# Adaptive-layer-norm transformer block: causal rotary attention and dequantized gated feed-forward

A Trainium2 kernel in Tile, and a series of changes to it. Each change is traced through the code, then its result is given.

The kernel walks 32 units (batch, head group, head), each with eight query tiles. TensorE computes scores into PSUM, VectorE scales and masks them while reducing the negated maximum, ScalarE exponentiates them, and `turned` transposes them by 32×32 VectorE blocks followed by DMAs into `pTs`. Work for the previous and next unit (`values`, `project_out`, `project_qk`, `project_v`) and for the layer norms and feed-forward weights is interleaved by the trip index `i`. SBUF pools hold a fixed number of slots per tag, `ps_mm` has four one-bank slots and `ps_sc` two two-bank slots. Tracked reads, writes and slot releases order the engines.

## The inputs

The reference program's inputs, by name, type and shape:

~~~text
L0_attn_x: float32 [2, 1024, 256]
L0_attn_Wq: float32 [256, 2048]
L0_attn_bq: float32 [2048]
L0_attn_Wk: float32 [256, 2048]
L0_attn_bk: float32 [2048]
L0_attn_Wv: float32 [256, 2048]
L0_attn_bv: float32 [2048]
L0_attn_Wo: float32 [2048, 256]
L0_attn_bo: float32 [256]
L0_ffn_wq_gate: int32 [704, 256]
L0_ffn_s_gate: float32 [704]
L0_ffn_wq_up: int32 [704, 256]
L0_ffn_s_up: float32 [704]
L0_ffn_wq_down: int32 [256, 704]
L0_ffn_s_down: float32 [256]
L0_c: float32 [2, 256]
L0_wmod: float32 [256, 1536]
~~~

## The kernel

This version passes the check below.

~~~python
from contextlib import ExitStack
import numpy as np
import concourse.bass as bass
import concourse.tile as tile
from concourse import mybir
from concourse.bass import ts
from concourse.masks import make_identity
from concourse._compat import with_exitstack
F32 = mybir.dt.float32
I32 = mybir.dt.int32
AF = mybir.ActivationFunctionType
ALU = mybir.AluOpType
PSUM = bass.MemoryType.PSUM
P = 128
B, S, D = 2, 1024, 256
H, DH = 16, 128
HID = 704
NT = S // P
KC = D // P
HG = 2
NG = H // HG
NF = (HID + P - 1) // P
QB = 512
NB = S // QB
EPS = 1e-5
ZERO_POINT = 128.0
SCALE = DH ** -0.5
MASKED = -1e37
FLT_MAX = float(np.finfo(np.float32).max)
@with_exitstack
def adaln_block(ctx: ExitStack, tc: tile.TileContext, a, cos_d, sin_d, out):
    nc = tc.nc
    pool = lambda name, bufs, **k: ctx.enter_context(tc.tile_pool(name=name, bufs=bufs, **k))
    const = pool("const", 1)
    small = pool("small", 6)
    xnp = pool("xn", 4)
    fpool = pool("f", 2)
    ps_mm = pool("ps_mm", 4, space=PSUM)
    ps_sc = pool("ps_sc", 2, space=PSUM)
    x = [const.tile([P, NT, D], F32, name=f"x{b}") for b in range(B)]
    x_d = a["L0_attn_x"]
    rows = const.tile([66, P], F32, name="rows")
    nc.gpsimd.memset(rows, 0.0)
    R_BQ, R_BK, R_BV, R_C, R_SD, R_SG, R_SU = 0, 16, 32, 48, 52, 54, 60
    def load_x(b, eng):
        for q in range(4):
            eng.dma_start(
                x[b][:, 2 * q : 2 * q + 2, :],
                x_d[b, 2 * q * P : (2 * q + 2) * P, :].rearrange("(t p) d -> p t d", p=P),
            )
    load_x(0, nc.sync)
    for r, name in ((R_BQ, "L0_attn_bq"), (R_BK, "L0_attn_bk"), (R_BV, "L0_attn_bv")):
        nc.scalar.dma_start(rows[r : r + H, :], a[name].rearrange("(h p) -> h p", p=P))
    nc.scalar.dma_start(rows[R_C : R_C + 4, :], a["L0_c"].rearrange("b (k p) -> (b k) p", p=P))
    nc.scalar.dma_start(rows[R_SD : R_SD + 2, :], a["L0_ffn_s_down"].rearrange("(k p) -> k p", p=P))
    full = (HID // P) * P
    for r, name in ((R_SG, "L0_ffn_s_gate"), (R_SU, "L0_ffn_s_up")):
        nc.scalar.dma_start(rows[r : r + NF - 1, :], a[name][:full].rearrange("(k p) -> k p", p=P))
        nc.scalar.dma_start(
            rows[r + NF - 1 : r + NF, : HID - full],
            a[name][full:].rearrange("(k p) -> k p", k=1),
        )
    ident = const.tile([P, P], F32, name="ident")
    make_identity(nc, ident)
    mask = const.tile([P, NT, P], F32, name="mask")
    nc.gpsimd.memset(mask, 0.0)
    nc.gpsimd.affine_select(
        out=mask[:, NT - 1, :],
        in_=mask[:, NT - 1, :],
        compare_op=ALU.is_ge,
        fill=MASKED,
        base=0,
        pattern=[[-1, P]],
        channel_multiplier=1,
    )
    eps_t = const.tile([P, 1], F32, name="eps_t")
    nc.gpsimd.memset(eps_t, EPS)
    ones = const.tile([P, P], F32, name="ones")
    nc.gpsimd.memset(ones, 1.0)
    cols = const.tile([P, 66], F32, name="cols")
    modT = const.tile([P, 4, KC, B], F32, name="modT")
    gate = {
        (n, b): const.tile([P, D], F32, name=f"g{n}{b}") for n in ("a", "b") for b in range(B)
    }
    bo_bc = const.tile([P, D], F32, name="bo_bc")
    nc.scalar.dma_start(bo_bc, a["L0_attn_bo"].rearrange("(o d) -> o d", o=1).to_broadcast([P, D]))
    bvacc = const.tile([P, D], F32, name="bvacc")
    nc.gpsimd.memset(bvacc, 0.0)
    wmod = fpool.tile([P, KC, 6 * D], F32, tag="f", name="wmod")
    for k in range(KC):
        nc.scalar.dma_start(wmod[:, k, :], a["L0_wmod"][k * P : (k + 1) * P, :])
    pt = ps_mm.tile([P, 512], F32, tag="mm", name="pt_cols")
    nc.tensor.transpose(pt[:, :66], rows, ident[:66, :66])
    nc.vector.tensor_copy(cols, pt[:, :66])
    sc = const.tile([P, B, KC], F32, name="sc")
    nc.scalar.activation(sc.rearrange("p b k -> p (b k)"), cols[:, R_C : R_C + 4], AF.Silu)
    sc_bc = fpool.tile([P, B, KC, P], F32, tag="f", name="sc_bc")
    for b in range(B):
        for k in range(KC):
            nc.vector.tensor_scalar(sc_bc[:, b, k, :], ones, sc[:, b, k : k + 1], None, ALU.mult)
    pm = ps_mm.tile([P, 512], F32, tag="mm", name="pm")
    for n, m in enumerate((0, 1, 3, 4)):
        for f in range(KC):
            at = (n * KC + f) * B
            for k in range(KC):
                nc.tensor.matmul(
                    pm[:, at : at + B],
                    wmod[:, k, m * D + f * P : m * D + (f + 1) * P],
                    sc[:, :, k],
                    start=(k == 0),
                    stop=(k == KC - 1),
                )
    nc.vector.tensor_copy(modT.rearrange("p n f b -> p (n f b)"), pm[:, : 4 * KC * B])
    for n in (1, 3):
        nc.vector.tensor_scalar(modT[:, n], modT[:, n], 1.0, None, ALU.add)
    for n, m in (("a", 2), ("b", 5)):
        for b in range(B):
            pg = ps_mm.tile([P, 512], F32, tag="mm", name=f"pg_{n}{b}")
            for k in range(KC):
                nc.tensor.matmul(
                    pg[:, :D],
                    sc_bc[:, b, k, :],
                    wmod[:, k, m * D : (m + 1) * D],
                    start=(k == 0),
                    stop=(k == KC - 1),
                )
            sgn = xnp.tile([P, D], F32, tag="xn", name=f"sgn_{n}{b}")
            nc.vector.tensor_scalar(sgn, pg[:, :D], 0.0, 2.0, ALU.is_ge, ALU.mult)
            mag = xnp.tile([P, D], F32, tag="xn", name=f"mag_{n}{b}")
            nc.vector.tensor_scalar(mag, pg[:, :D], -1.0, None, ALU.mult)
            nc.vector.scalar_tensor_tensor(mag, pg[:, :D], 0.25, mag, ALU.max, ALU.max)
            nc.vector.scalar_tensor_tensor(gate[n, b], sgn, -1.0, mag, ALU.add, ALU.mult)
    hpool = pool("hT", 1)
    wpool = pool("w", 2)
    vpool = pool("v", 2)
    qkpool = pool("qk", 2)
    rot = pool("rot", 2)
    ppool = pool("p", 3)
    ptpool = pool("pT", 1)
    opool = pool("attnT", 2)
    h2pool = pool("h2", 1)
    cos_t = hpool.tile([P, S], F32, name="cos_t")
    sin_t = hpool.tile([P, S], F32, name="sin_t")
    stats = {}
    def ln_stats(b, name):
        mv = small.tile([P, NT, 2], F32, tag="mv", name=f"mv_{name}{b}", bufs=2)
        for t in range(NT):
            st = small.tile([P, 6], F32, tag="st", name=f"st_{name}{b}_{t}")
            nc.vector.bn_stats(st, x[b][:, t, :])
            nc.vector.bn_aggr(mv[:, t, :], st)
        rstd = small.tile([P, NT], F32, tag="rstd", name=f"rstd_{name}{b}", bufs=2)
        nc.scalar.activation(rstd, mv[:, :, 1], AF.Sqrt, bias=eps_t)
        nc.vector.reciprocal(rstd, rstd)
        stats[b, name] = mv, rstd
    xns = {}
    def ln_scale(b, name, blk):
        mv, rstd = stats[b, name]
        for t in range(4 * blk, 4 * blk + 4):
            xn = xnp.tile([P, D], F32, tag="xn", name=f"xn_{name}{b}_{t}")
            nc.vector.tensor_scalar(
                xn, x[b][:, t, :], mv[:, t, 0:1], rstd[:, t : t + 1], ALU.subtract, ALU.mult
            )
            xns[b, name, t] = xn
    def ln_turn(b, name, blk, which, dest):
        for f in range(KC):
            pt = ps_mm.tile([P, 512], F32, tag="mm", name=f"ptx_{name}{b}_{blk}_{f}")
            for j in range(4):
                nc.tensor.transpose(
                    pt[:, ts(j, P)], xns[b, name, 4 * blk + j][:, ts(f, P)], ident
                )
            nc.vector.tensor_scalar(
                dest[:, f, :],
                pt,
                modT[:, which + 1, f, b : b + 1],
                modT[:, which, f, b : b + 1],
                ALU.mult,
                ALU.add,
            )
    wT = {n: const.tile([P, KC, HID], F32, name=f"w{n}T") for n in ("gate", "up")}
    wdT = [const.tile([P, NF, D], F32, name=f"wdT{b}") for b in range(B)]
    deqs = {}
    def ffn_weight_load(n, r_s):
        raw = fpool.tile([P, NF, D], I32, tag="f", name=f"raw_{n}")
        src = a[f"L0_ffn_wq_{n}"]
        nc.scalar.dma_start(raw[:, : NF - 1, :], src[:full].rearrange("(c p) d -> p c d", p=P))
        nc.scalar.dma_start(raw[: HID - full, NF - 1, :], src[full:])
        deq = fpool.tile([P, NF, D], F32, tag="f", name=f"deq_{n}")
        for c in range(NF):
            m = min(P, HID - c * P)
            nc.gpsimd.tensor_scalar(
                deq[:m, c, :],
                raw[:m, c, :],
                -ZERO_POINT,
                cols[:m, r_s + c : r_s + c + 1],
                ALU.add,
                ALU.mult,
            )
        deqs[n] = deq
    def ffn_weight_turn(n, k):
        for c0, c1 in ((0, 4), (4, NF)):
            pt = ps_mm.tile([P, 512], F32, tag="mm", name=f"ptw_{n}{k}{c0}")
            for c in range(c0, c1):
                m = min(P, HID - c * P)
                nc.tensor.transpose(
                    pt[:, (c - c0) * P : (c - c0) * P + m], deqs[n][:m, c, ts(k, P)], ident[:m, :m]
                )
            w = min(c1 * P, HID) - c0 * P
            nc.scalar.copy(wT[n][:, k, c0 * P : c0 * P + w], pt[:, :w])
    def ffn_down_load():
        raw = fpool.tile([P, KC, HID], I32, tag="f", name="raw_down")
        nc.scalar.dma_start(raw, a["L0_ffn_wq_down"].rearrange("(k p) h -> p k h", p=P))
        deq = fpool.tile([P, KC, NF * P], F32, tag="f", name="deq_down")
        nc.gpsimd.memset(deq[:, :, HID:], 0.0)
        for k in range(KC):
            nc.gpsimd.tensor_scalar(
                deq[:, k, :HID],
                raw[:, k, :],
                -ZERO_POINT,
                cols[:, R_SD + k : R_SD + k + 1],
                ALU.add,
                ALU.mult,
            )
        deqs["down"] = deq
    def ffn_down_turn(c0):
        pt = ps_mm.tile([P, 512], F32, tag="mm", name=f"ptw_down{c0}")
        for c in range(c0, c0 + 2):
            for k in range(KC):
                nc.tensor.transpose(
                    pt[:, (c - c0) * D + k * P : (c - c0) * D + (k + 1) * P],
                    deqs["down"][:, k, ts(c, P)],
                    ident,
                )
        for b in range(B):
            nc.vector.tensor_tensor(
                wdT[b][:, c0 : c0 + 2, :],
                pt.rearrange("p (c d) -> p c d", c=2),
                gate["b", b].unsqueeze(1).to_broadcast([P, 2, D]),
                ALU.mult,
            )
    hT = {}
    def load_proj(b, g):
        w = {}
        for n in ("q", "k", "v"):
            t = wpool.tile([P, KC, HG * DH], F32, tag=f"w{n}", name=f"w{n}_{b}{g}")
            nc.sync.dma_start(
                t, a[f"L0_attn_W{n}"][:, ts(g, HG * DH)].rearrange("(k p) n -> p k n", p=P)
            )
            w[n] = t
        weights[b, g] = w
    def load_out(b, g):
        t = wpool.tile([P, HG, D], F32, tag="wo", name=f"wo_{b}{g}")
        nc.sync.dma_start(
            t, a["L0_attn_Wo"][ts(g, HG * DH), :].rearrange("(h p) d -> p h d", p=P)
        )
        if b == 0:
            for h in range(HG):
                c = R_BV + g * HG + h
                bw = small.tile([P, D], F32, tag="bw", name=f"bw_{g}{h}", bufs=2)
                nc.gpsimd.tensor_scalar(bw, t[:, h, :], cols[:, c : c + 1], None, ALU.mult)
                nc.gpsimd.tensor_tensor(bvacc, bvacc, bw, ALU.add)
        for h in range(HG):
            nc.gpsimd.tensor_tensor(t[:, h, :], t[:, h, :], gate["a", b], ALU.mult)
        weights[b, g]["o"] = t
    gbo = {}
    def bias_row():
        pb = ps_mm.tile([P, 512], F32, tag="mm", name="pbias")
        nc.tensor.matmul(pb[:, :D], ones, bvacc, start=True, stop=True)
        nc.vector.tensor_tensor(bo_bc, pb[:, :D], bo_bc, ALU.add)
        for b in range(B):
            gbo[b] = const.tile([P, D], F32, name=f"gbo{b}")
            nc.gpsimd.tensor_tensor(gbo[b], gate["a", b], bo_bc, ALU.mult)
    def add_bias(b, t):
        nc.gpsimd.tensor_tensor(x[b][:, t, :], x[b][:, t, :], gbo[b], ALU.add)
    vs, qks, outs, dens, rdens, probs, pTs = {}, {}, {}, {}, {}, {}, {}
    weights = {}
    def project_v(b, g, t):
        if t == 0:
            vs[b, g] = vpool.tile([P, NT, HG * DH], F32, tag="v", name=f"v_{b}{g}")
        pv = ps_mm.tile([P, 512], F32, tag="mm", name=f"pv_{b}{g}{t}")
        for j in range(2):
            n, r = divmod(t + j, QB // P)
            for k in range(KC):
                nc.tensor.matmul(
                    pv[:, ts(j, HG * DH)],
                    hT[b, n][:, k, ts(r, P)],
                    weights[b, g]["v"][:, k, :],
                    start=(k == 0),
                    stop=(k == KC - 1),
                )
        nc.scalar.copy(vs[b, g][:, t : t + 2, :].rearrange("p t d -> p (t d)"), pv)
    def project_qk(u, s, n):
        b, g, h = u
        head = g * HG + h
        if n == 0:
            qks[u, s] = qkpool.tile([P, S], F32, tag=f"{s}T", name=f"{s}T_{b}{g}{h}")
        dst = qks[u, s]
        pq = ps_mm.tile([P, 512], F32, tag="mm", name=f"p{s}_{b}{g}{h}{n}")
        for k in range(KC):
            nc.tensor.matmul(
                pq,
                weights[b, g][s][:, k, ts(h, DH)],
                hT[b, n][:, k, :],
                start=(k == 0),
                stop=(k == KC - 1),
            )
        c = (R_BQ if s == "q" else R_BK) + head
        sl, half = ts(n, QB), DH // 2
        r1 = rot.tile([P, QB], F32, tag="r1", name=f"r1_{s}{b}{g}{h}{n}")
        for to, of in ((slice(0, half), slice(half, DH)), (slice(half, DH), slice(0, half))):
            nc.vector.scalar_tensor_tensor(
                r1[to], pq[of], cols[of, c : c + 1], sin_t[of, sl], ALU.add, ALU.mult
            )
        nc.vector.scalar_tensor_tensor(
            dst[:, sl], pq, cols[:, c : c + 1], cos_t[:, sl], ALU.add, ALU.mult
        )
        nc.gpsimd.tensor_tensor(dst[:, sl], dst[:, sl], r1, ALU.add)
    def score(u, i):
        b, g, h = u
        tag = f"{b}{g}{h}{i}"
        qT, kT = qks[u, "q"], qks[u, "k"]
        L = (i + 1) * P
        if i == 0:
            dens[u] = small.tile([P, NT], F32, tag="den", name=f"den_{tag}", bufs=2)
            rdens[u] = small.tile([P, NT], F32, tag="rden", name=f"rden_{tag}", bufs=2)
        ps = ps_sc.tile([P, S], F32, tag="sc", name=f"ps_{tag}")
        for c in range(0, L, 512):
            e = min(L, c + 512)
            nc.tensor.matmul(ps[:, c:e], qT[:, ts(i, P)], kT[:, c:e], start=True, stop=True)
        nmax = small.tile([P, 1], F32, tag="nmax", name=f"nmax_{tag}")
        nc.vector.tensor_tensor_reduce(
            ps[:, :L],
            ps[:, :L],
            mask[:, NT - 1 - i :, :].rearrange("p t k -> p (t k)"),
            -SCALE,
            FLT_MAX,
            ALU.add,
            ALU.min,
            nmax,
        )
        return ps, nmax
    def expo(u, i, ps, nmax):
        b, g, h = u
        tag = f"{b}{g}{h}{i}"
        L = (i + 1) * P
        p = ppool.tile([P, S], F32, tag="p", name=f"p_{tag}")
        nc.scalar.activation(
            p[:, :L], ps[:, :L], AF.Exp, bias=nmax, scale=-1.0, accum_out=dens[u][:, i : i + 1]
        )
        probs[u, i] = p
    t32 = [const.tile([P, 4 * 2 * NT * 32], F32, name=f"t32_{j}") for j in range(2)]
    for t in t32:
        nc.gpsimd.memset(t, 0.0)
    turns = [0]
    def turned(u, i):
        b, g, h = u
        blk = i // 4
        KT = 4 * (blk + 1)
        J = 4 if blk == 0 else 2
        t = t32[turns[0] % 2].rearrange("p (c j k b) -> p c j k b", c=4, j=J, k=KT)
        p = probs.pop((u, i))
        nc.vector.transpose(
            t[:, :, i % J, : i + 1, :].rearrange("p c k b -> p k c b"),
            p[:, : (i + 1) * P].rearrange("p (k c a) -> p k c a", c=4, a=32),
        )
        if i % 4 == 0:
            pTs[u, blk] = ptpool.tile(
                [P, 4, 4, KT, 32], F32, tag=f"pT{blk}", name=f"pT_{b}{g}{h}{blk}"
            )
        if i % J < J - 1:
            return
        at = i % 4 + 1 - J
        for c in range(4):
            for r in range(4):
                nc.sync.dma_start(
                    pTs[u, blk][32 * c : 32 * c + 32, r, at : at + J], t[32 * r : 32 * r + 32, c]
                )
        turns[0] += 1
    pos = {}
    def values(u, blk, k0, k1):
        b, g, h = u
        if blk == 0 and k0 == 0:
            outs[u] = opool.tile([P, S], F32, tag="o", name=f"o_{b}{g}{h}")
        if k0 == 0:
            pos[u, blk] = ps_mm.tile([P, 512], F32, tag="mm", name=f"po_{b}{g}{h}{blk}")
        po = pos[u, blk]
        last = 4 * blk + 3
        pT = pTs[u, blk].rearrange("p r i k b -> p i r k b")
        for k in range(k0, k1):
            off = max(0, k - 4 * blk)
            nc.tensor.matmul(
                po[:, off * P :],
                vs[b, g][:, k, ts(h, DH)],
                pT[:, off:, :, k, :],
                start=(k == 0),
                stop=(k == last),
            )
        if k1 == last + 1:
            nc.scalar.copy(outs[u][:, ts(blk, QB)], po)
    def project_out(u, t):
        b, g, h = u
        if t % 4 == 0:
            nc.vector.reciprocal(rdens[u][:, t : t + 4], dens[u][:, t : t + 4])
        py = ps_mm.tile([P, 512], F32, tag="mm", name=f"py_{b}{g}{h}{t}")
        nc.tensor.matmul(
            py[:, :D], outs[u][:, ts(t, P)], weights[b, g]["o"][:, h, :], start=True, stop=True
        )
        nc.vector.scalar_tensor_tensor(
            x[b][:, t, :], py[:, :D], rdens[u][:, t : t + 1], x[b][:, t, :], ALU.mult, ALU.add
        )
    h2s, gTs = {}, {}
    def new_h2(b, blk):
        where, tag = (hpool, f"hT{blk}") if b else (h2pool, f"h2{blk}")
        h2s[b, blk] = where.tile([P, KC, QB], F32, tag=tag, name=f"h2_{b}{blk}")
        return h2s[b, blk]
    def hidden(b, blk, c):
        if c == 0:
            gTs[b, blk] = fpool.tile([P, NF, QB], F32, tag="f", name=f"gT_{b}{blk}")
        m = min(P, HID - c * P)
        pg = ps_sc.tile([P, S], F32, tag="sc", name=f"pgu_{b}{blk}{c}")
        for j, n in enumerate(("gate", "up")):
            for k in range(KC):
                nc.tensor.matmul(
                    pg[:m, ts(j, QB)],
                    wT[n][:, k, c * P : c * P + m],
                    h2s[b, blk][:, k, :],
                    start=(k == 0),
                    stop=(k == KC - 1),
                )
        sg = ppool.tile([P, QB], F32, tag="p", name=f"sg_{b}{blk}{c}")
        nc.scalar.activation(sg[:m], pg[:m, :QB], AF.Silu)
        nc.vector.tensor_tensor(gTs[b, blk][:m, c, :], sg[:m], pg[:m, QB:], ALU.mult)
    def down(b, blk, j):
        t = blk * 4 + j
        pd = ps_mm.tile([P, 512], F32, tag="mm", name=f"pd_{b}{t}")
        for c in range(NF):
            m = min(P, HID - c * P)
            nc.tensor.matmul(
                pd[:, :D],
                gTs[b, blk][:m, c, ts(j, P)],
                wdT[b][:m, c, :],
                start=(c == 0),
                stop=(c == NF - 1),
            )
        yo = rot.tile([P, D], F32, tag="r1", name=f"yo_{b}{t}")
        nc.vector.tensor_tensor(yo, pd[:, :D], x[b][:, t, :], ALU.add)
        nc.sync.dma_start(out[b, ts(t, P), :], yo)
    units = [(b, g, h) for b in range(B) for g in range(NG) for h in range(HG)]
    N = len(units)
    def extras(n, i):
        if n == 3 and i == 2:
            ffn_weight_load("gate", R_SG)
        if n == 4 and i in (1, 5):
            ffn_weight_turn("gate", i // 4)
        if n == 5 and i == 2:
            ffn_weight_load("up", R_SU)
        if n == 6 and i in (1, 5):
            ffn_weight_turn("up", i // 4)
        if n == 7 and i == 2:
            ffn_down_load()
        if n == 8 and i in (1, 3, 5):
            ffn_down_turn(i - 1)
        if n == 13 and i == 6:
            ln_stats(1, "a")
        if n == 14 and i in (3, 6):
            ln_scale(1, "a", i // 3 - 1)
        if n == 14 and i in (5, 7):
            blk = i // 2 - 2
            hT[1, blk] = hpool.tile([P, KC, QB], F32, tag=f"hT{blk}", name=f"hT1_{blk}")
            ln_turn(1, "a", blk, 0, hT[1, blk])
        if n == 14 and i == 2:
            bias_row()
        if n == 15:
            add_bias(0, i)
        if n == 20:
            add_bias(1, i)
        if n == 17 and i == 0:
            ln_stats(0, "b")
        if n == 17 and i in (2, 4):
            ln_scale(0, "b", i // 2 - 1)
        if n == 17 and i in (3, 5):
            blk = i // 2 - 1
            ln_turn(0, "b", blk, 2, new_h2(0, blk))
    with tc.manual_schedule():
        load_proj(0, 0)
        nc.scalar.dma_start(cos_t, cos_d)
        nc.scalar.dma_start(sin_t, sin_d)
        load_out(0, 0)
        load_x(1, nc.sync)
        ln_stats(0, "a")
        for blk in range(NB):
            hT[0, blk] = hpool.tile([P, KC, QB], F32, tag=f"hT{blk}", name=f"hT0_{blk}")
            ln_scale(0, "a", blk)
            ln_turn(0, "a", blk, 0, hT[0, blk])
            for s in ("q", "k"):
                project_qk(units[0], s, blk)
        for t in (0, 2):
            project_v(0, 0, t)
        for n, u in enumerate(units):
            b, g, h = u
            prev = units[n - 1] if n else None
            nxt = units[n + 1] if n + 1 < N else None
            nb, ng = (b, g + 1) if g + 1 < NG else (b + 1, 0)
            more = nb < B
            if h == 0 and more:
                load_proj(nb, ng)
            for i in range(NT):
                ps, nmax = score(u, i)
                if i >= 1:
                    turned(u, i - 1)
                elif prev:
                    turned(prev, NT - 1)
                expo(u, i, ps, nmax)
                extras(n, i)
                if i in (1, 3, 4, 6) and nxt:
                    project_qk(nxt, *{1: ("q", 0), 3: ("k", 0), 4: ("q", 1), 6: ("k", 1)}[i])
                if i in (3, 4, 5) and prev:
                    values(prev, 1, *((0, 2), (2, 4), (4, 8))[i - 3])
                if i == 7:
                    values(u, 0, 0, 4)
                if i in (0, 2):
                    if h == 0:
                        project_v(b, g, 4 + i)
                    elif more:
                        project_v(nb, ng, i)
                if prev:
                    for t in ((0,), (1,), (2,), (3,), (), (4,), (5,), (6, 7))[i]:
                        project_out(prev, t)
                if i == 7 and h == 0 and more:
                    load_out(nb, ng)
        u = units[-1]
        hidden(0, 0, 0)
        turned(u, 7)
        for t in range(4):
            project_out(u, t)
        hidden(0, 0, 1)
        values(u, 1, 0, 8)
        hidden(0, 0, 2)
        hidden(0, 0, 3)
        for t in range(4, NT):
            project_out(u, t)
        hidden(0, 0, 4)
        ln_stats(1, "b")
        ln_scale(1, "b", 0)
        hidden(0, 0, 5)
        for c in range(NF):
            hidden(0, 1, c)
            if c in (1, 2, 3, 4):
                down(0, 0, c - 1)
        ln_turn(1, "b", 0, 2, new_h2(1, 0))
        ln_scale(1, "b", 1)
        for c in range(NF):
            hidden(1, 0, c)
            if c in (1, 2, 3, 4):
                down(0, 1, c - 1)
        ln_turn(1, "b", 1, 2, new_h2(1, 1))
        for c in range(NF):
            hidden(1, 1, c)
            if c in (1, 2, 3, 4):
                down(1, 0, c - 1)
        for j in range(4):
            down(1, 1, j)
_INS = [
    "L0_attn_x", "L0_attn_Wq", "L0_attn_bq", "L0_attn_Wk", "L0_attn_bk", "L0_attn_Wv",
    "L0_attn_bv", "L0_attn_Wo", "L0_attn_bo", "L0_ffn_wq_gate", "L0_ffn_s_gate",
    "L0_ffn_wq_up", "L0_ffn_s_up", "L0_ffn_wq_down", "L0_ffn_s_down", "L0_c", "L0_wmod",
]
def _rotary_tables():
    f = np.float32
    inv = f(1.0) / f(10000.0) ** (np.arange(0, DH, 2, dtype=f) / f(DH))
    pos = np.outer(np.arange(S, dtype=f), inv).T
    cos, sin = np.cos(pos), np.sin(pos)
    return (
        np.ascontiguousarray(np.concatenate([cos, cos]).astype(f)),
        np.ascontiguousarray(np.concatenate([sin, -sin]).astype(f)),
    )
def kernel(**inputs):
    import concourse.bacc as bacc
    from concourse.bass_utils import run_bass_kernel_spmd
    nc = bacc.Bacc(
        "TRN2", target_bir_lowering=False, num_devices=1, dynamic_dma_scratch_size=4096
    )
    arrays, args = {}, {}
    def given(name, v):
        v = np.ascontiguousarray(v)
        arrays[name] = v
        return nc.dram_tensor(name, v.shape, mybir.dt.from_np(v.dtype), kind="ExternalInput").ap()
    for name in _INS:
        args[name] = given(f"in_{name}", inputs[name])
    cos, sin = _rotary_tables()
    cos_d, sin_d = given("rotary_cos", cos), given("rotary_sin", sin)
    out = nc.dram_tensor("out_0", (B, S, D), F32, kind="ExternalOutput").ap()
    with tile.TileContext(nc) as tc:
        adaln_block(tc, args, cos_d, sin_d, out)
    r = run_bass_kernel_spmd(nc, [arrays], core_ids=[0])
    return r.results[0]["out_0"]
~~~

## The check

Each version is built for the chip and then run in the instruction-level simulator with its race detector on. The run must end, and the outputs must be finite and agree with the reference within bounds. A version can fail by a data race (a PSUM bank conflict among them), a semaphore race, a deadlock, NaN or inf, wrong values, a read of memory that it has not written, or a refusal by the build. The simulator fills memory that was never written with NaN and refuses most reads of bytes that still belong to an earlier tile. Tile gives a tile its slot at its first write; tiles of one tag take their slots in the order in which the code first writes them, while other ready work may be reordered; a deadlock over slots is found when the kernel is built.

## Change 1, to the kernel above

~~~diff
--- before.py
+++ after.py
@@ -493,7 +493,7 @@
             ln_turn(0, "a", blk, 0, hT[0, blk])
             for s in ("q", "k"):
                 project_qk(units[0], s, blk)
-        for t in (0, 2):
+        for t in range(0, NT, 2):
             project_v(0, 0, t)
         for n, u in enumerate(units):
             b, g, h = u
~~~

The prologue now calls `project_v(0, 0, t)` for t = 0, 2, 4 and 6 instead of 0 and 2, while the calls inside the unit loop stay as they are. Two things are to be checked: whether every write of `vs[0, 0]` for t = 4 and 6 leaves the values that `values` must read, and whether `hT[0, 1]` and `weights[0, 0]["v"]` are written before the prologue calls read them.

`project_v` draws from `vpool` only under `if t == 0:`, so the prologue's four calls fill rows 0 to 7 of one `vs[0, 0]`. In unit 0, `project_v(b, g, 4 + i)` runs at i = 0 and 2 and writes rows 4:6 and 6:8 again. Its operands are unchanged: the `hT1` slot passes to batch 1 only in unit 14, and `load_proj(0, 1)` takes the other `wv` slot. Both writes store the same products, and `values` first reads k = 4 to 7 at i = 5 of unit 1, after both.

For t = 4 and 6, `divmod(t + j, QB // P)` gives n = 1 and r = 0 to 3. `hT[0, 1]` is filled by `ln_turn(0, "a", blk, 0, hT[0, blk])` at blk = 1, above these calls, and `load_proj(0, 0)` opens the schedule. Both writers stand earlier, so the tracked dependencies hold the matmuls back until the data is there. Each call keeps one of four `mm` slots until its `nc.scalar.copy`, so none stays taken.

Verdict: it passes the check.

Result: the version passed the check.

## Change 2, on top of change 1

~~~diff
--- before.py
+++ after.py
@@ -461,8 +461,8 @@
             ffn_down_turn(i - 1)
         if n == 13 and i == 6:
             ln_stats(1, "a")
-        if n == 14 and i in (3, 6):
-            ln_scale(1, "a", i // 3 - 1)
+        if n == 14 and i in (3, 5):
+            ln_scale(1, "a", i // 2 - 1)
         if n == 14 and i in (5, 7):
             blk = i // 2 - 2
             hT[1, blk] = hpool.tile([P, KC, QB], F32, tag=f"hT{blk}", name=f"hT1_{blk}")
~~~

In unit 14, the `ln_scale` call for block 1 of batch 1 moves from i = 6 to i = 5, and the block index becomes `i // 2 - 1`. Two things are to be checked: whether each block is scaled once and before the `ln_turn` that reads it, and whether the four `xn` slots held by block 0 can be released to block 1's first writes.

`i // 2 - 1` gives 0 at i = 3 and 1 at i = 5, and `ln_turn` runs for block 0 at i = 5 and block 1 at i = 7. `ln_stats(1, "a")` ran in unit 13. Each block is scaled once, and each turn stands after its scaling.

At i = 5 the four writes of block 1 stand above the turn of block 0, whose tiles fill all four `xn` slots. Those slots are freed by eight TensorE transposes, four into each of two `ptx` tiles. Of the four `mm` slots, `pos[prev, 1]` holds one from i = 3, and the `pq` tile of i = 4 is drained by VectorE instructions that stand before block 1's writes. Three slots are thus open to two `ptx` tiles.

The transposes need only block 0's tiles, `ident` and those slots. They run while VectorE waits, the `xn` slots come free, block 1 is written, and VectorE then reaches the two `tensor_scalar` reads of `pt`. No circle closes.

Verdict: it passes the check.

Result: the version passed the check.

## Change 3, to the kernel above

~~~diff
--- before.py
+++ after.py
@@ -320,8 +320,8 @@
         qT, kT = qks[u, "q"], qks[u, "k"]
         L = (i + 1) * P
         if i == 0:
-            dens[u] = small.tile([P, NT], F32, tag="den", name=f"den_{tag}", bufs=2)
-            rdens[u] = small.tile([P, NT], F32, tag="rden", name=f"rden_{tag}", bufs=2)
+            dens[u] = small.tile([P, NT], F32, tag="den", name=f"den_{tag}", bufs=3)
+            rdens[u] = small.tile([P, NT], F32, tag="rden", name=f"rden_{tag}", bufs=3)
         ps = ps_sc.tile([P, S], F32, tag="sc", name=f"ps_{tag}")
         for c in range(0, L, 512):
             e = min(L, c + 512)
@@ -473,12 +473,12 @@
             add_bias(0, i)
         if n == 20:
             add_bias(1, i)
-        if n == 17 and i == 0:
+        if n == 17 and i == 2:
             ln_stats(0, "b")
-        if n == 17 and i in (2, 4):
+        if n == 17 and i in (3, 5):
             ln_scale(0, "b", i // 2 - 1)
-        if n == 17 and i in (3, 5):
-            blk = i // 2 - 1
+        if n == 17 and i in (4, 6):
+            blk = i // 2 - 2
             ln_turn(0, "b", blk, 2, new_h2(0, blk))
     with tc.manual_schedule():
         load_proj(0, 0)
@@ -513,8 +513,8 @@
                 extras(n, i)
                 if i in (1, 3, 4, 6) and nxt:
                     project_qk(nxt, *{1: ("q", 0), 3: ("k", 0), 4: ("q", 1), 6: ("k", 1)}[i])
-                if i in (3, 4, 5) and prev:
-                    values(prev, 1, *((0, 2), (2, 4), (4, 8))[i - 3])
+                if i in (4, 5, 6) and prev:
+                    values(prev, 1, *((0, 2), (2, 4), (4, 8))[i - 4])
                 if i == 7:
                     values(u, 0, 0, 4)
                 if i in (0, 2):
@@ -522,20 +522,25 @@
                         project_v(b, g, 4 + i)
                     elif more:
                         project_v(nb, ng, i)
-                if prev:
-                    for t in ((0,), (1,), (2,), (3,), (), (4,), (5,), (6, 7))[i]:
-                        project_out(prev, t)
-                if i == 7 and h == 0 and more:
+                if i in (0, 1) and n > 1:
+                    project_out(units[n - 2], 6 + i)
+                if i < 4 and prev:
+                    project_out(prev, i)
+                if i == 7 and prev:
+                    project_out(prev, 4)
+                    project_out(prev, 5)
+                if i == 2 and h == 1 and more:
                     load_out(nb, ng)
         u = units[-1]
         hidden(0, 0, 0)
         turned(u, 7)
+        for t in (6, 7):
+            project_out(units[-2], t)
         for t in range(4):
             project_out(u, t)
-        hidden(0, 0, 1)
+        for c in (1, 2, 3):
+            hidden(0, 0, c)
         values(u, 1, 0, 8)
-        hidden(0, 0, 2)
-        hidden(0, 0, 3)
         for t in range(4, NT):
             project_out(u, t)
         hidden(0, 0, 4)
~~~

The change delays `values(prev, 1, ...)`, several `project_out` calls and batch 0's second layer norm, moves `load_out`, reorders the tail, and gives `den` and `rden` three buffers. Two things are to be checked: whether the single `pT1` slot can pass from `prev` to `u` when `turned(u, 5)` precedes the last `values(prev, 1, ...)`, and whether `ln_stats(0, "b")` follows every `project_out` into `x[0]`.

`turned(u, 4)` names `pTs[u, 1]` but returns before its DMAs; the first write is the sixteen DMAs of `turned(u, 5)` at i = 6. They wait for the single `pT1` slot, whose last reader is the (4, 8) call of `values` later in that trip. Those matmuls read `pTs[prev, 1]`, completed by `turned(prev, NT - 1)` at i = 0, plus `vs` and the open `po`. `score(u, 6)` and `project_qk` before them use nothing from the waiting DMAs. TensorE therefore finishes and the slot passes.

Unit 15 is the last of batch 0. Its `project_out` calls run in unit 16 for t = 0 to 3 at i = 0 to 3 and t = 4, 5 at i = 7, then in unit 17 for t = 6, 7 at i = 0, 1. `add_bias(0, i)` ran in unit 15. `ln_stats(0, "b")` at i = 2 follows them all.

The moved `load_out` at i = 2 takes the `wo` slot last read by `project_out(units[n - 2], 6 + i)` at i = 1, so two `wo` slots suffice. `load_out(0, 7)` now runs in unit 13, still before `bias_row` in unit 14 reads `bvacc`. `outs[units[n - 2]]` is also last read at i = 1, before `outs[u]` is first written at i = 7, so two `attnT` slots suffice.

Verdict: it passes the check.

Result: the version passed the check.

## Change 4, to the kernel above

~~~diff
--- before.py
+++ after.py
@@ -33,9 +33,10 @@
     pool = lambda name, bufs, **k: ctx.enter_context(tc.tile_pool(name=name, bufs=bufs, **k))
     const = pool("const", 1)
     small = pool("small", 6)
-    xnp = pool("xn", 4)
+    xnp = pool("xn", 5)
     fpool = pool("f", 2)
-    ps_mm = pool("ps_mm", 4, space=PSUM)
+    ps_tr = pool("ps_tr", 2, space=PSUM)
+    ps_mm = pool("ps_mm", 2, space=PSUM)
     ps_sc = pool("ps_sc", 2, space=PSUM)
     x = [const.tile([P, NT, D], F32, name=f"x{b}") for b in range(B)]
     x_d = a["L0_attn_x"]
@@ -89,7 +90,7 @@
     wmod = fpool.tile([P, KC, 6 * D], F32, tag="f", name="wmod")
     for k in range(KC):
         nc.scalar.dma_start(wmod[:, k, :], a["L0_wmod"][k * P : (k + 1) * P, :])
-    pt = ps_mm.tile([P, 512], F32, tag="mm", name="pt_cols")
+    pt = ps_tr.tile([P, 512], F32, tag="tr", name="pt_cols")
     nc.tensor.transpose(pt[:, :66], rows, ident[:66, :66])
     nc.vector.tensor_copy(cols, pt[:, :66])
     sc = const.tile([P, B, KC], F32, name="sc")
~~~

The change gives `xnp` a fifth buffer, halves `ps_mm` to two buffers, and opens a two-buffer PSUM pool `ps_tr` from which only `pt_cols` is drawn. Two things are to be checked: whether SBUF and the eight PSUM banks hold the resized pools, and whether two `mm` slots let every other tile proceed while `pos[prev, 1]` stays open from i = 3 to 5.

The Trainium skill's page "SBUF — State Buffer" gives 224 KiB active per partition, from which the descriptor scratch is taken; `dynamic_dma_scratch_size=4096` leaves 220 KiB. Without rounding, `const` holds 68.5 KiB and 348 bytes, and `small` 2 KiB and 488 bytes. Five `xn` buffers take 5 KiB, then `f` 24, `h`, `w`, `v` and `qk` 16 each, `rot` 4, `p` 12, `pT` 24 and `attnT` 8. That is 211.5 KiB and 836 bytes. `h2`, opened last, needs two 4 KiB tags, and the total passes 220 KiB by 324 bytes.

In PSUM, `ps_tr` and `ps_mm` take two banks each and `ps_sc` two times two, which is exactly eight. `pos[prev, 1]` holds one `mm` slot from i = 3 to 5. Every other `mm` tile is drained by instructions of its own call, so they pass through the second slot one after another and no circle of waits forms.

PSUM and its slots are sufficient, but SBUF has no 8 KiB left for `h2`, so the build stops at that pool.

Verdict: the build refuses it.

Result: the version was refused by the build.

~~~text
ValueError: Not enough space for pool "h2" with 8 kb per partition, max_allocated=0 in MemoryType.SB. There was 7.25 kb per partition left
  Pool allocated at kernel.py:33
  line 594, in kernel: adaln_block(tc, args, cos_d, sin_d, out)
~~~

## Change 5, on top of change 3

~~~diff
--- before.py
+++ after.py
@@ -320,8 +320,8 @@
         qT, kT = qks[u, "q"], qks[u, "k"]
         L = (i + 1) * P
         if i == 0:
-            dens[u] = small.tile([P, NT], F32, tag="den", name=f"den_{tag}", bufs=3)
-            rdens[u] = small.tile([P, NT], F32, tag="rden", name=f"rden_{tag}", bufs=3)
+            dens[u] = small.tile([P, NT], F32, tag="den", name=f"den_{tag}", bufs=2)
+            rdens[u] = small.tile([P, NT], F32, tag="rden", name=f"rden_{tag}", bufs=2)
         ps = ps_sc.tile([P, S], F32, tag="sc", name=f"ps_{tag}")
         for c in range(0, L, 512):
             e = min(L, c + 512)
~~~

The tags `den` and `rden` go back from three buffers to two, with the later `project_out` calls kept. Two things are to be checked: whether the last read of `dens[units[n - 2]]` precedes the first write of `dens[u]` in `expo`, and whether at most two `rdens` tiles are live between their first `reciprocal` and the `project_out(units[n - 2], 7)` that reads last.

`dens[u]` is first written by `accum_out=dens[u][:, i : i + 1]` at i = 0 of unit n. `dens[units[n - 2]]` is read only by the `reciprocal` under `if t % 4 == 0:`. Its t = 0 call runs at i = 0 of unit n − 1 and its t = 4 call, `project_out(prev, 4)`, at i = 7 there. The calls with t = 6 and 7 in unit n read `rdens` but not `dens`. The last read thus stands before the first write, and two `den` tiles are live at most.

`rdens[prev]` is first written by `project_out(prev, i)` at i = 0 of unit n. `rdens[units[n - 2]]` is still live until `project_out(units[n - 2], 6 + i)` at i = 1, which makes two. The tile before it, of units[n − 3], was last read at i = 1 of unit n − 1, so its slot is free.

After the loop, `rdens` of unit 31 takes the slot of unit 29, whose t = 7 call ran at i = 1 of unit 31. No first write waits on a reader that stands behind it.

Verdict: it passes the check.

Result: the version passed the check.
